# A change to a kernel

A Trainium2 kernel in raw Bass. Each change is traced through the code before it is run; then its result is given, and at the end why.

## The inputs

The reference program's inputs, by name, type and shape:

~~~text
x: float32 [1250, 512]
src: int32 [20000]
dst: int32 [20000]
L0_gnn_W1: float32 [512, 1024]
L0_gnn_att_src1: float32 [4, 256]
L0_gnn_att_dst1: float32 [4, 256]
L0_gnn_b1: float32 [1024]
L0_gnn_W2: float32 [1024, 1024]
L0_gnn_att_src2: float32 [4, 256]
L0_gnn_att_dst2: float32 [4, 256]
L0_gnn_b2: float32 [1024]
L0_gnn_fcW: float32 [1024, 512]
L0_gnn_fcb: float32 [512]
L0_ffn_gate_w: float32 [8, 512]
L0_ffn_gate_b: float32 [8]
L0_ffn_w1: float32 [8, 512, 2048]
L0_ffn_b1: float32 [8, 2048]
L0_ffn_w2: float32 [8, 2048, 512]
L0_ffn_b2: float32 [8, 512]
~~~

## The kernel

This version passes the check below. Parts that the changes do not touch are left out, as marked.

~~~python
import numpy as np
from contextlib import ExitStack
import concourse.bass as bass
from concourse import mybir
from concourse.bass import ds
N, E = 1250, 20000
D, HEADS, HID, C1 = 512, 4, 256, 1024
NE, TOPK, FF = 8, 2, 2048
CAP = int(1.2 * N / NE)
SLOPE, EPS_LN, EPS_SM = 0.2, 1e-5, 1e-16
P = 125
NT = N // P
HALF = 5 * P
HX = HID + 1
FCB = (7, 0, 1)
CE = 125
NCH = E // CE
CR = NCH // 2
GC = 4
NG = NCH // GC
CAPP = 188
TS = CAPP // 2
SLOTS = NE * CAPP
ROW = D + 4
PARTS = 3 * NE
BIG = 2.0 ** 64
BATCHES = ((0, 5), (5, 8), (8, NT))
NO_SLOT = SLOTS
FM = FF // 128
KD = D // 128
KC = C1 // 128
MASKED = 1e30
CNT_W = 512
ATTS = 5
RING = 5
SMALL = 1980
SIDE = 5 * 512
SIDES = 8 * HEADS + 2
def program(nc, x, src, dst, W1, as1, ad1, b1, W2, as2, ad2, b2, fcW, fcb,
            gate_w, gate_b, w1, mb1, w2, mb2, out):
    dt, ALU, ACT, AX = mybir.dt, mybir.AluOpType, mybir.ActivationFunctionType, mybir.AxisListType
    f32, bf16, f16, i32, i16 = dt.float32, dt.bfloat16, dt.float16, dt.int32, dt.int16
    xg = nc.dram_tensor("xg", [SLOTS, ROW], f32, kind="Internal").ap()
    with ExitStack() as ctx:
        def sb(name, shape, d=f32):
            return ctx.enter_context(nc.sbuf_tensor(name, shape, d))
        def sem(name):
            return ctx.enter_context(nc.semaphore(name))
        areaA = sb("areaA", [128, NT * HEADS * HX])
        areaB = sb("areaB", [128, KC * N])
        areaC = sb("areaC", [128, NT * N])
        areaW = sb("areaW", [128, KC * C1])
        def view(area, at, n, d=f32):
            size = {f32: 1, i32: 1}.get(d, 2)
            cols = -(-n // size)
            v = area[:, at:at + cols]
            return (v if d == f32 else v.bitcast(d))[:, 0:n], at + cols
        a = 0
        wideI, a = view(areaA, a, 2 * N - P, bf16)
        iotaN, a = view(areaA, a, N, f16)
        edgeT, a = view(areaA, a, 2 * NCH)
        ohS, a = view(areaA, a, GC * N, bf16)
        ohD, a = view(areaA, a, GC * 126, bf16)
        ctmp, a = view(areaA, a, 2 * N)
        assert a <= NT * HEADS * HX
        a = 0
        edgeI, a = view(areaB, KD * C1, 4 * CE, i32)
        edgeF, a = view(areaB, a, 4 * CE)
        grpI, a = view(areaB, a, GC * CE, i32)
        grpF, a = view(areaB, a, GC * CE)
        ohS = ohS.rearrange("p (g n) -> p g n", g=GC)
        ohD = ohD.rearrange("p (g n) -> p g n", g=GC)
        ctmp = ctmp.rearrange("p (g n) -> p g n", g=2)
        edgeI = edgeI.rearrange("p (g n) -> p g n", g=4)
        edgeF = edgeF.rearrange("p (g n) -> p g n", g=4)
        hx = areaA[:, :].rearrange("p (t h c) -> p t h c", t=NT, h=HEADS)
# ... lines 77 to 80 left out
        CT, _ = view(areaC, 0, NT * N, i16)
        mask, _ = view(areaC, NT * N // 2, NT * N, bf16)
        CT = CT.rearrange("p (t n) -> p t n", t=NT)
# ... lines 84 to 113 left out
        WSZ = KD * FF
# ... lines 115 to 119 left out
        work = sb("work", [128, (4 + RING) * HALF + 5 * HX + 512])
        att_bc = work[:, 0:2 * C1].rearrange("p (a c) -> p a c", a=2)
        watt = work[:, 2 * C1:(2 + ATTS) * C1].rearrange("p (a c) -> p a c", a=ATTS)
        ring = work[:, 0:(4 + RING) * HALF].rearrange("p (r n) -> p r n", r=4 + RING)
        rbc = [[ring[:, 0], ring[:, 1]], [ring[:, 2], ring[:, 3]]]
        pring = ring[:, 4:4 + RING]
        osum = work[:, (4 + RING) * HALF:(4 + RING) * HALF + 5 * HX].rearrange("p (t c) -> p t c", t=5)
        a = 4 * C1
        gmm, a = view(work, a, 2)
        gdiag, a = view(work, a, 2 * NG)
        gup, a = view(work, a, NG)
        gdn, a = view(work, a, NG)
        hit, a = view(work, a, NG)
        hit2, a = view(work, a, NG)
        hitv, a = view(work, a, 2 * NG)
        zrow, a = view(work, a, ROW)
        gdiag = gdiag.rearrange("p (a g) -> p a g", a=2)
        hitv = hitv.rearrange("p (a g) -> p a g", a=2)
        prod = work[:, (4 + RING) * HALF + 5 * HX:]
        junkb = work[:, (4 + RING) * HALF:(4 + RING) * HALF + N].bitcast(bf16).rearrange("p (b n) -> p b n", b=2)
        x2 = work[:, 0:NT * D].rearrange("p (t d) -> p t d", t=NT)
        identF = sb("identF", [128, 128])
        identB = sb("identB", [128, 128], bf16)
# ... lines 143 to 153 left out
        def sm(n, d=f32):
            nonlocal s
            v, s = view(small, s, n, d)
            return v
# ... lines 158 to 174 left out
        ones = sm(128)
        tlo = sm(1)
        thi = sm(1)
        bnd = sm(4)
        tri10 = sm(NT)
        bndI = sm(NT, i32)
# ... lines 181 to 195 left out
        vrow = areaA[:, 9400:9400 + 128]
        vrow2 = areaA[:, 9528:9528 + 128]
        vrow3 = areaA[:, 9656:9656 + D]
        PS = ctx.enter_context(nc.psum_tensor("PS", [128, 8 * 512], f32))
        def bank(b, n=512, p=128, at=0):
            return PS[0:p, 512 * b + at:512 * b + at + n]
        (l_edge, l_grp, l_x, l_W1, l_att0, l_att1, l_W2, l_fcW, l_v1, l_v2, l_v3, l_fcb, l_gb, l_zero,
         l_outs) = [sem("l_" + n) for n in
                    "edge grp x W1 att0 att1 W2 fcW v1 v2 v3 fcb gb zero outs".split()]
        l_xr = [sem("l_x0"), sem("l_x1")]
        (pool_const, edge_f, grp_f, edge_T, edge_cols, g_bc, g_cols, g_rows, g_ready, v_T, v_cols) = [
            sem(n) for n in ("pool_const edge_f grp_f edge_T edge_cols g_bc g_cols g_rows g_ready v_T v_cols").split()]
        var_eps, std, xn_ready, xn_T, xnT_ready = [sem(n) for n in "var_eps std xn_ready xn_T xnT_ready".split()]
        oh_ready, oh_free, c_done, ctmp_ready, mask_ready, c_T, ct_ready = [
            sem(n) for n in "oh_ready oh_free c_done ctmp_ready mask_ready c_T ct_ready".split()]
        watt_ready, watt_used, wa_ready = [sem(n) for n in "watt_ready watt_used wa_ready".split()]
        rows_mm, rows_ready, cols_T, cols_ready, mbc, m_tile, h_mm, h_ready, r_cols, r_T, rowsR_ready = [
            sem(n) for n in
# ... lines 214 to 235 left out
        CONST = {n: i + 1 for i, n in enumerate("ones tlo thi gup gdn tri10 iotaN eiota lowE lowP sel hx number".split())}
        dve_step, act_step, pool_step = sem("dve_step"), sem("act_step"), sem("pool_step")
        class Steps:
            def __init__(self, eng, sm_):
                self.eng, self.sem, self.n = eng, sm_, 0
            def link(self, ins):
                ins.then_inc(self.sem, 1)
                self.n = self.n + 1
                self.eng.wait_ge(self.sem, self.n)
        def groups_of(eng, t):
            v = eng.value_load(bndI[0:1, ds(t, 1)], min_val=0, max_val=CNT_W * 64 * NG - 1)
            lo = v & (CNT_W - 1)
            return lo, lo + ((v // CNT_W) & 63), v // (CNT_W * 64) - lo
        def settle(eng):
            eng.sem_inc(settled, 1)
        block = ctx.enter_context(nc.Block())
        @block.sync
        def _(sp):
            sp.dma_start(edgeI[0:CR, 0:2, :], src.rearrange("(r p k) -> p r k", r=2, p=CR)).then_inc(l_edge, 16)
            sp.dma_start(edgeI[0:CR, 2:4, :], dst.rearrange("(r p k) -> p r k", r=2, p=CR)).then_inc(l_edge, 16)
            sp.dma_start(grpI[0:NG, :], dst.rearrange("(g k) -> g k", g=NG)).then_inc(l_grp, 16)
            sp.dma_start(xs[0:P, :, :], x.rearrange("(t p) d -> p t d", p=P)).then_inc(l_x, 16)
            sp.dma_start(W1s[:, :, :], W1.rearrange("(k p) c -> p k c", p=128)).then_inc(l_W1, 16)
            sp.dma_start(vrow, mb1.rearrange("e (m p) -> (e m) p", p=128)).then_inc(l_v1, 16)
            sp.dma_start(vrow2[0:32, :], mb2.rearrange("e (m p) -> (e m) p", p=128)).then_inc(l_v2, 16)
            sp.dma_start(vrow2[32:40, :], b1.rearrange("(m p) -> m p", p=128)).then_inc(l_v2, 16)
            sp.dma_start(vrow2[40:48, :], b2.rearrange("(m p) -> m p", p=128)).then_inc(l_v2, 16)
            sp.dma_start(vrow3[0:NE, :], gate_w).then_inc(l_v3, 16)
            sp.dma_start(gb_bc[0:P, :], gate_b.rearrange("(a e) -> a e", a=1).to_broadcast([P, NE])).then_inc(l_gb, 16)
            sp.wait_ge(zeros_ready, 1)
            sp.dma_start(xg[0:12 * 124, :].rearrange("(p t) d -> p t d", t=12),
                         zrow[0:124, :].unsqueeze(1).to_broadcast([124, 12, ROW])).then_inc(l_zero, 16)
            sp.dma_start(xg[12 * 124:SLOTS, :], zrow[0:SLOTS - 12 * 124, :]).then_inc(l_zero, 16)
            sp.wait_ge(xn_T, NT)
            sp.dma_start(W2s[:, :, :], W2.rearrange("(k p) c -> p k c", p=128)).then_inc(l_W2, 16)
            sp.wait_ge(h_mm, 2 * 2 * NT)
            sp.dma_start(fcWs[:, :, :], fcW.rearrange("(k p) c -> p k c", p=128)).then_inc(l_fcW, 16)
            sp.wait_ge(sums, 5 * 2 * 2 * HEADS)
            sp.dma_start(fcb_bc[0:P, :], fcb.rearrange("(a e) -> a e", a=1).to_broadcast([P, D])).then_inc(l_fcb, 16)
            for t in range(NT):
                if t >= 2:
                    sp.wait_ge(xr_used, t - 1)
                sp.dma_start(xring[0:P, t % 2, :], x[P * t:P * t + P, :]).then_inc(l_xr[t % 2], 16)
            w1_v = w1.rearrange("e (k p) c -> e p k c", p=128)
            w2_v = w2.rearrange("e (k p) c -> e p k c", p=128)
            sp.dma_start(w1s[0][:, :, :], w1_v[0]).then_inc(w1_in[0], 16)
            sp.wait_ge(fc_mm, NT)
            sp.dma_start(w2s[0][:, :, :], w2_v[0]).then_inc(w2_in[0], 16)
            sp.dma_start(w1s[1][:, :, :], w1_v[1]).then_inc(w1_in[1], 16)
            for t in range(NT):
                sp.wait_ge(var2, t + 1)
                sp.dma_start(out[P * t:P * t + P, :], x2[0:P, t, :]).then_inc(l_outs, 16)
            sp.wait_ge(scat, 16 * 2 * NT)
            def load_rows(e, par):
                sp.dma_start(xr[0:TS, par, :, :],
                             xg[ds(e * CAPP, CAPP), :].rearrange("(t p) d -> p t d", p=TS)).then_inc(xr_in[par], 16)
            load_rows(0, 0)
            load_rows(1, 1)
            sp.dma_start(w2s[1][:, :, :], w2_v[1]).then_inc(w2_in[1], 16)
            with sp.Fori(0, NE // 2 - 1) as q:
                for par in range(2):
                    e = q * 2 + par
                    sp.wait_ge(gate_ready, e + 1)
                    settle(sp)
                    sp.wait_ge(xg_T, 2 * e + 2)
                    settle(sp)
                    load_rows(e + 2, par)
                    sp.wait_ge(up_mm, FM * e + FM)
                    sp.dma_start(w1s[par][:, :, :], w1_v[ds(e + 2, 1)].rearrange("a p k c -> p (a k) c")).then_inc(w1_in[par], 16)
                    sp.wait_ge(dn_mm, 4 * e + 4)
                    sp.dma_start(w2s[par][:, :, :], w2_v[ds(e + 2, 1)].rearrange("a p k c -> p (a k) c")).then_inc(w2_in[par], 16)
        @block.gpsimd
        def _(pool):
# ... lines 309 to 313 left out
            g.memset(maskedC[:], MASKED)
            g.memset(ones[:], 1.0).then_inc(pool_const, 1)
            g.iota(tlo[0:NT, :], pattern=[[0, 1]], base=0, channel_multiplier=P,
                   allow_small_or_imprecise_dtypes=True).then_inc(pool_const, 1)
            g.iota(thi[0:NT, :], pattern=[[0, 1]], base=P - 1, channel_multiplier=P,
                   allow_small_or_imprecise_dtypes=True).then_inc(pool_const, 1)
            g.iota(gup[0:NT, :], pattern=[[1, NG]], base=1, channel_multiplier=0,
                   allow_small_or_imprecise_dtypes=True).then_inc(pool_const, 1)
            g.iota(gdn[0:NT, :], pattern=[[-1, NG]], base=NG, channel_multiplier=0,
                   allow_small_or_imprecise_dtypes=True).then_inc(pool_const, 1)
            st.link(g.memset(tri10[0:NT, :], 1.0))
            g.affine_select(out=tri10[0:NT, :], in_=tri10[0:NT, :], compare_op=ALU.is_gt, fill=0.0, base=0,
                            pattern=[[1, NT]], channel_multiplier=-1).then_inc(pool_const, 1)
            g.iota(iotaN[:, :], pattern=[[1, N]], base=0, channel_multiplier=0,
                   allow_small_or_imprecise_dtypes=True).then_inc(pool_const, 1)
            pool.wait_ge(pool_const, CONST["iotaN"])
            g.memset(zrow[:, :], 0.0).then_inc(zeros_ready, 1)
            for i, av in enumerate((as1, ad1)):
                pool.dma_start(att_bc[:, i, :], av.rearrange("(a h) c -> a (h c)", a=1).to_broadcast([128, C1]))\
                    .then_inc(l_att0, 16)
            g.iota(eiota[:, :], pattern=[[1, NE]], base=0, channel_multiplier=0,
                   allow_small_or_imprecise_dtypes=True).then_inc(pool_const, 1)
            st.link(g.memset(lowE[:, :, :], 1.0))
            g.affine_select(out=lowE[:, :, :], in_=lowE[:, :, :], compare_op=ALU.is_gt, fill=0.0, base=0,
                            pattern=[[1, NE], [-1, NE]], channel_multiplier=0).then_inc(pool_const, 1)
            st.link(g.memset(lowP[:, :], 1.0))
            g.affine_select(out=lowP[:, :], in_=lowP[:, :], compare_op=ALU.is_gt, fill=0.0, base=0,
                            pattern=[[-1, P]], channel_multiplier=1).then_inc(pool_const, 1)
            st.link(g.memset(sel[:, :, :], 0.0))
            for i in range(3):
                ins = g.affine_select(out=sel[:, :, :], in_=sel[:, :, :], compare_op=ALU.not_equal, fill=1.0,
                                      base=-8 * i, pattern=[[-1, 9], [0, P]], channel_multiplier=1)
                if i < 2:
                    st.link(ins)
            ins.then_inc(pool_const, 1)
            pool.wait_ge(l_att0, 32)
            pool.wait_ge(l_W1, 16)
            pool.wait_ge(g_ready, 1)
            pool.wait_ge(l_zero, 32)
            for n in range(2 * KD):
                if n >= ATTS:
# ... lines 355 to 357 left out
            pool.wait_ge(c_T, 3 * NT)
            pool.wait_ge(v_cols, 3)
            pool.wait_ge(mask_ready, NT)
            g.memset(hx[:, :, :, HID:HX], 1.0).then_inc(pool_const, 1)
            def products(k):
                for q in range(4):
                    i, c = q // 2, q % 2
                    pool.wait_ge(watt_used, 2 * KD + 4 * k + q)
                    settle(pool)
                    g.tensor_tensor(out=prod, in0=W2s[:, ds(k, 1), 512 * c:512 * c + 512].rearrange("p a n -> p (a n)"),
                                    in1=att2[:, i, 512 * c:512 * c + 512], op=ALU.mult).then_inc(watt_ready, 1)
            pool.wait_ge(h_mm, 2 * NT)
            for i, av in enumerate((as2, ad2)):
                pool.dma_start(att2[:, i, :], av.rearrange("(a h) c -> a (h c)", a=1).to_broadcast([128, C1]))\
                    .then_inc(l_att1, 16)
            pool.wait_ge(l_att1, 32)
            pool.wait_ge(l_W2, 16)
            with pool.Fori(0, KC) as k:
                products(k)
            pool.wait_ge(l_fcb, 16)
            pool.wait_ge(side_mm, 2 * SIDES)
            for t in range(NT):
# ... lines 380 to 382 left out
            g.iota(xn2[0:P, :, D:D + 1], pattern=[[-P, NT], [0, 1]], base=N, channel_multiplier=-1,
                   allow_small_or_imprecise_dtypes=True).then_inc(pool_const, 1)
            pool.wait_ge(l_zero, 32)
            for n, (t0, t1) in enumerate(BATCHES):
# ... lines 387 to 417 left out
        def _(act):
            sc = nc.scalar
            def counts_out(t, par, first):
                act.wait_ge(c_done, t + 1)
                if not first:
                    act.wait_ge(c_T, 3 * t - 3)
                settle(act)
                sc.activation(mask[0:P, ds(t, 1), :].rearrange("p a n -> p (a n)"), PS[0:P, 1536 * par:1536 * par + N],
                              ACT.Relu, scale=-MASKED, bias=maskedC[0:P, :]).then_inc(mask_ready, 1)
                sc.activation(ctmp[0:P, par, :], PS[0:P, 1536 * par:1536 * par + N], ACT.Copy).then_inc(ctmp_ready, 1)
            def counts_T_out(t, par):
                for q in range(3):
                    b = (4, 4, 2)[q]
                    act.wait_ge(c_T, 3 * t + q + 1)
                    sc.activation(CT[0:P, 4 * q:4 * q + b, ds(t * P, P)],
                                  bank(6 + q % 2, b * P, P).rearrange("p (b n) -> p b n", b=b),
                                  ACT.Copy).then_inc(ct_ready, 1)
# ... lines 435 to 455 left out
                def h_out(l_, t, c):
                    n = 2 * NT * l_ + 2 * t + c
                    act.wait_ge(h_mm, n + 1)
                    if n == 0:
                        act.wait_ge(pool_const, CONST["hx"])
                    sc.activation(hx[0:P, t, 2 * c:2 * c + 2, 0:HID],
                                  bank(7 - c, 512, P).rearrange("p (h n) -> p h n", h=2), ACT.Copy).then_inc(h_ready, 1)
# ... lines 463 to 466 left out
                def parts_out(n_):
                    act.wait_ge(r_T, n_)
                    for q in range(3):
                        n = (500, 500, 250)[q]
                        sc.activation(rows3[:, 500 * q:500 * q + n], bank(q, n, PARTS), ACT.Copy).then_inc(rowsR_ready, 1)
# ... lines 472 to 490 left out
                def side(n, kind, half, h, base=SIDE):
                    act.wait_ge(side_mm, n + 1)
                    settle(act)
                    if kind < 2:
                        ins = sc.activation(rbc[half][kind][0:P, :], PS[0:P, base:base + HALF], ACT.Copy)
                    else:
                        src_ = PS[:, base:base + 640].rearrange("p (t n) -> p t n", t=5)[:, :, 0:P]
                        k = 2 * h + kind - 2
                        dst_ = featT[:, ds(k, 1), HALF * half:HALF * half + HALF].rearrange("p a (t n) -> p (a t) n", t=5)
                        ins = sc.activation(dst_, src_, ACT.Relu, bias=bcol[:, ds(k, 1)])
                    ins.then_inc(side_out, 1)
                s0 = SIDES * l
                def sums_out(b, u, first):
                    if not first:
                        act.wait_ge(side_mm, s0 + 4 * u)
                    for it in (1, 3):
                        act.wait_ge(sums, b * 5 - 4 + it)
                        sc.activation(osum[0:P, it, :], bank(it, HX, P), ACT.Copy).then_inc(o_act, 1)
# ... lines 509 to 581 left out
            def expert(e, par):
                for q in range(2):
                    act.wait_ge(xg_T, 2 * e + q + 1)
                    sc.activation(xgT[:, par, 2 * q:2 * q + 2, :],
                                  bank(q, 2 * CAPP).rearrange("p (k n) -> p k n", k=2), ACT.Copy).then_inc(xgT_ready, 1)
                for m in range(FM):
                    act.wait_ge(up_mm, e * FM + m + 1)
                    settle(act)
                    sc.activation(hT[:, m, :], bank(2 + m % 2, CAPP), ACT.Gelu,
                                  bias=b1cols[:, ds(e * FM + m, 1)]).then_inc(up_ready, 1)
            with act.Fori(0, NE // 2) as q:
                for par in range(2):
                    expert(q * 2 + par, par)
        @block.vector
        def _(dve):
            v = nc.vector
            st = Steps(dve, dve_step)
            v.memset(wideI[:, :], 0.0).then_inc(wide_ready, 1)
            dve.wait_ge(wide_ready, 1)
            dve.wait_ge(pool_const, CONST["ones"])
            v.tensor_copy(wideI[:, N - P:N - P + 128], identF[:, :]).then_inc(wide_ready, 1)
            v.tensor_copy(identB[:, :], identF[:, :]).then_inc(wide_ready, 1)
            dve.wait_ge(l_grp, 16)
            st.link(v.tensor_copy(grpF[0:NG, :], grpI[0:NG, :]))
            dve.wait_ge(l_edge, 32)
            v.tensor_copy(edgeF[0:CR, :, :], edgeI[0:CR, :, :]).then_inc(edge_f, 1)
            v.tensor_reduce(out=gmm[0:NG, 0:1], in_=grpF[0:NG, :], axis=AX.X, op=ALU.min)
            st.link(v.tensor_reduce(out=gmm[0:NG, 1:2], in_=grpF[0:NG, :], axis=AX.X, op=ALU.max))
            dve.wait_ge(pool_const, CONST["gdn"])
            v.tensor_scalar(gdiag[0:NG, 0, :], identF[0:NG, 0:NG], gmm[0:NG, 0:1], None, ALU.mult)
            v.tensor_scalar(gdiag[0:NG, 1, :], identF[0:NG, 0:NG], gmm[0:NG, 1:2], None, ALU.mult).then_inc(g_cols, 1)
            dve.wait_ge(edge_T, 1)
            v.tensor_copy(edgeT[0:CE, :], bank(0, 2 * NCH, CE)).then_inc(edge_cols, 1)
            dve.wait_ge(g_bc, 1)
            v.tensor_scalar(hit[0:NT, :], bank(1, NG, NT), thi[0:NT, :], None, ALU.is_le)
            st.link(v.tensor_scalar(hit2[0:NT, :], bank(1, NG, NT, NG), tlo[0:NT, :], None, ALU.is_ge))
            st.link(v.tensor_tensor(out=hit[0:NT, :], in0=hit[0:NT, :], in1=hit2[0:NT, :], op=ALU.mult))
            v.tensor_tensor(out=hitv[0:NT, 0, :], in0=hit[0:NT, :], in1=gup[0:NT, :], op=ALU.mult)
            st.link(v.tensor_tensor(out=hitv[0:NT, 1, :], in0=hit[0:NT, :], in1=gdn[0:NT, :], op=ALU.mult))
            v.tensor_reduce(out=bnd[0:NT, 1:2], in_=hitv[0:NT, 0, :], axis=AX.X, op=ALU.max)
            st.link(v.tensor_reduce(out=bnd[0:NT, 0:1], in_=hitv[0:NT, 1, :], axis=AX.X, op=ALU.max))
            v.tensor_scalar(bnd[0:NT, 0:1], bnd[0:NT, 0:1], -1.0, float(NG), ALU.mult, ALU.add)
            st.link(v.tensor_scalar(bnd[0:NT, 1:2], bnd[0:NT, 1:2], 1.0, None, ALU.max))
            st.link(v.tensor_scalar(bnd[0:NT, 3:4], bnd[0:NT, 1:2], -1.0, None, ALU.add))
            st.link(v.tensor_tensor(out=bnd[0:NT, 0:1], in0=bnd[0:NT, 0:1], in1=bnd[0:NT, 3:4], op=ALU.min))
            st.link(v.tensor_tensor(out=bnd[0:NT, 2:3], in0=bnd[0:NT, 1:2], in1=bnd[0:NT, 0:1], op=ALU.subtract))
            st.link(v.tensor_scalar(bnd[0:NT, 3:4], bnd[0:NT, 0:1], 64.0, None, ALU.mult))
            st.link(v.tensor_tensor(out=bnd[0:NT, 3:4], in0=bnd[0:NT, 3:4], in1=bnd[0:NT, 2:3], op=ALU.add))
            v.tensor_scalar(bnd[0:NT, 3:4], bnd[0:NT, 3:4], float(CNT_W), None, ALU.mult).then_inc(g_rows, 1)
            dve.wait_ge(g_rows, 2)
            v.tensor_copy(bndI[0:1, :], bank(1, NT, 1, 256)).then_inc(g_ready, 1)
            dve.wait_ge(pool_const, CONST["iotaN"])
            dve.wait_ge(g_ready, 1)
            def onehots(t):
                lo, hi, shift = groups_of(dve, t)
                with dve.Fori(lo, hi) as r:
                    g = nc.s_assert_within(r + shift, 0, NG - 1)
                    for k in range(GC):
                        dve.wait_ge(oh_free, r * GC + k + 1)
                        v.tensor_scalar(ohD[0:CE, k, 0:P], iotaN[0:CE, ds(t * P, P)],
                                        edgeT[0:CE, ds(g * GC + (NCH + k), 1)], None, ALU.is_equal)
                        v.tensor_scalar(ohS[0:CE, k, :], iotaN[0:CE, :],
                                        edgeT[0:CE, ds(g * GC + k, 1)], None, ALU.is_equal).then_inc(oh_ready, 1)
            def att2_sums(k, q):
                i, c = q // 2, q % 2
                dve.wait_ge(watt_ready, 2 * KD + 4 * k + q + 1)
                v.tensor_reduce(out=wa[1][:, ds(k, 1), 4 * i + 2 * c:4 * i + 2 * c + 2],
                                in_=prod.rearrange("p (h c) -> p h c", h=2).unsqueeze(1), axis=AX.X,
                                op=ALU.add).then_inc(watt_used, 1)
            def att_sums(n):
                dve.wait_ge(watt_ready, n + 1)
                v.tensor_reduce(out=wa[0][:, n // 2, 4 * (n % 2):4 * (n % 2) + 4],
                                in_=watt[:, n % ATTS, :].rearrange("p (h c) -> p h c", h=HEADS),
                                axis=AX.X, op=ALU.add).then_inc(watt_used, 1)
            dve.wait_ge(edge_cols, 1)
            onehots(0)
            dve.wait_ge(l_x, 16)
            for t in range(NT):
                ins = v.bn_stats(out=stat[0:P, t, :], in_=xs[0:P, t, :])
# ... lines 661 to 665 left out
            v.tensor_scalar(nmean[0:P, :], mv[0:P, :, 0], -1.0, None, ALU.mult)
            dve.wait_ge(v_T, 3)
            v.tensor_copy(b1cols[:, :], bank(6, 128)).then_inc(v_cols, 1)
            v.tensor_copy(vcols[:, :], bank(6, 48, 128, 128)).then_inc(v_cols, 1)
            v.tensor_copy(gwT[:, :, :], bank(6, KD * NE, 128, 256).rearrange("p (k e) -> p k e", k=KD)).then_inc(v_cols, 1)
            dve.wait_ge(std, 1)
            v.reciprocal(rstd[0:P, :], sd[0:P, :]).then_inc(ln_ready, 1)
# ... lines 673 to 678 left out
            def layer(l):
# ... lines 680 to 683 left out
                def in_parts():
                    for i in range(2):
                        st.link(v.tensor_copy(colsB[0:P], rr[0:P]))
                        v.tensor_copy(cols3[0:P, :, i, :], colsB[0:P])
                        st.link(v.tensor_tensor(out=rr[0:P], in0=rr[0:P], in1=colsB[0:P], op=ALU.subtract))
                    v.tensor_copy(cols3[0:P, :, 2, :], rr[0:P]).then_inc(r_cols, 1)
# ... lines 690 to 694 left out
                for h in range(HEADS):
                    dve.wait_ge(mbc, HEADS * l + h + 1)
                    for t in range(NT):
                        n = (HEADS * l + h) * NT + t
# ... lines 699 to 715 left out
                def weights(b, j, half):
                    dve.wait_ge(exp_ready, b * NT + j + 1)
                    p = pring[0:P, j % RING, :]
                    v.tensor_tensor(out=p, in0=p, in1=CT[0:P, j, HALF * half:HALF * half + HALF],
                                    op=ALU.mult).then_inc(p_ready, 1)
                def sums_out(b, u, first):
                    if not first:
                        dve.wait_ge(side_mm, s0 + 4 * u)
                    for it in (0, 2, 4):
                        dve.wait_ge(sums, b * 5 - 4 + it)
                        v.tensor_copy(osum[0:P, it, :], bank(it, HX, P)).then_inc(o_dve, 1)
                def divide(b):
                    dve.wait_ge(o_dve, 3 * b)
                    dve.wait_ge(o_act, 2 * b)
                    v.tensor_scalar(rsum[0:P, 0, :], osum[0:P, :, HID], EPS_SM, None, ALU.add).then_inc(s_eps, 1)
                    dve.wait_ge(s_eps, b)
                    v.reciprocal(rsum[0:P, 1, :], rsum[0:P, 0, :]).then_inc(s_inv, 1)
                    dve.wait_ge(s_inv, b)
                    v.tensor_tensor(out=osum[0:P, :, 0:HID], in0=osum[0:P, :, 0:HID],
                                    in1=rsum[0:P, 1, :].unsqueeze(2).to_broadcast([P, 5, HID]), op=ALU.mult).then_inc(o_norm, 1)
# ... lines 736 to 777 left out
            def over_tiles(col):
                return col.unsqueeze(1).to_broadcast([P, NT, NE])
            def over_experts(col):
                return col.unsqueeze(2).to_broadcast([P, NT, NE])
# ... lines 782 to 827 left out
            def slots(t0, t1):
                dve.wait_ge(cnt_used, 2 * t1)
                c = [cnt[0:P, a_, :, t0:t1] for a_ in range(3)]
                kp, ee = keep[0:P, :, t0:t1], e2[0:P, :, t0:t1]
                st.link(v.tensor_tensor(out=c[0], in0=c[0], in1=c[1], op=ALU.add))
                st.link(v.tensor_tensor(out=c[0], in0=c[0], in1=c[2], op=ALU.add))
                v.tensor_scalar(kp, c[0], float(CAP), None, ALU.is_lt)
                st.link(v.tensor_scalar(ee, ee, float(CAPP), float(-NO_SLOT), ALU.mult, ALU.add))
                st.link(v.tensor_tensor(out=c[0], in0=c[0], in1=ee, op=ALU.add))
                st.link(v.tensor_tensor(out=c[0], in0=c[0], in1=kp, op=ALU.mult))
                v.tensor_scalar(slotI[0:P, :, t0:t1], c[0], float(NO_SLOT), None, ALU.add).then_inc(slots_ready, 1)
            st.link(v.memset(cnt[0:P, :, :, :], 0.0))
            for i in range(2 * NT):
# ... lines 841 to 851 left out
                v.scalar_tensor_tensor(out=junk2[0:P, i % 2, :], in0=row[:, P * t:P * t + P], scalar=own, in1=lowP[0:P, :],
                                       op0=ALU.is_equal, op1=ALU.mult,
                                       accum_out=cnt[0:P, 2, k, t:t + 1]).then_inc(cnt_used, 1)
                if (t + 1) in [t1 for _, t1 in BATCHES] and k == 1:
                    slots(*BATCHES[[t1 for _, t1 in BATCHES].index(t + 1)])
            def expert(e, par, q, first):
                dve.wait_ge(xr_in[par], q * 16 + 16)
                last = xr[0:TS, par, :, :]
                v.tensor_scalar(idxI[0:TS, par, :], last[:, :, D], -1.0, float(N), ALU.mult, ALU.add).then_inc(idx_ready, 1)
                v.tensor_scalar(gate[0:TS, 2, :], last[:, :, D + 3], eiota[0:TS, ds(e, 1)], None,
                                ALU.is_equal).then_inc(meta_step, 1)
                dve.wait_ge(meta_step, 3 * e + 1)
                v.tensor_scalar(gate[0:TS, 3, :], gate[0:TS, 2, :], 0.0, None, ALU.is_equal)
# ... lines 865 to 882 left out
            def rows_out(e, par, d):
                dve.wait_ge(y_T, e * KD + d + 1)
                for t in range(2):
                    o = er[0:TS, par, t, 128 * d:128 * d + 128]
                    ins = v.scalar_tensor_tensor(out=o, in0=bank(6 + d % 2, 128, TS, 128 * t), scalar=gate[0:TS, par, t:t + 1],
                                                 in1=o, op0=ALU.mult, op1=ALU.add)
                ins.then_inc(er_ready, 1)
# ... lines 890 to 895 left out
        def _(pe):
            te = nc.tensor
            pe.sem_inc(oh_free, GC)
            pe.wait_ge(pool_const, CONST["ones"])
            def transpose(o, i_, n, k=None):
                return te.transpose(o, i_, identF[0:n, 0:n])
            pe.wait_ge(edge_f, 1)
            for i in range(4):
                ins = transpose(bank(0, CR, CE, CR * i), edgeF[0:CR, i, :], CR)
            ins.then_inc(edge_T, 1)
            pe.wait_ge(g_cols, 1)
            te.matmul(bank(1, 2 * NG, NT), ones[0:NG, 0:NT], gdiag[0:NG, :, :].rearrange("p a g -> p (a g)"),
                      start=True, stop=True).then_inc(g_bc, 1)
            pe.wait_ge(pool_const, CONST["tri10"])
            pe.wait_ge(g_rows, 1)
            eye = identF[0:NT, 0:NT]
            te.matmul(bank(1, NT, 1, 256), bnd[0:NT, 2:3], tri10[0:NT, 0:NT], start=True, stop=False)
            te.matmul(bank(1, NT, 1, 256), bnd[0:NT, 3:4], eye, start=False, stop=True).then_inc(g_rows, 1)
            pe.wait_ge(wide_ready, 3)
            pe.wait_ge(g_ready, 1)
            pe.wait_ge(edge_cols, 1)
            COLS = ((0, 512), (512, 1024), (1024, N))
            def counts(t, par, first):
                if not first:
                    pe.wait_ge(ctmp_ready, t - 1)
                lo, hi, _ = groups_of(pe, t)
                for c, (a0, a1) in enumerate(COLS):
                    te.matmul(bank(3 * par + c, a1 - a0, P), identB[0:P, 0:P],
                              wideI[0:P, ds(N - P - t * P + a0, a1 - a0)], start=True, stop=False)
                with pe.Fori(lo, hi) as r:
                    for k in range(GC):
                        n = r * GC + k
                        pe.wait_ge(oh_ready, n + 1)
                        for c, (a0, a1) in enumerate(COLS):
                            ins = te.matmul(bank(3 * par + c, a1 - a0, P), ohD[0:CE, k, 0:P], ohS[0:CE, k, a0:a1],
                                            start=False, stop=False)
                        ins.then_inc(oh_free, 1)
                for c in range(3):
                    ins = te.matmul(bank(3 * par + c, 1, P), wideI[0:P, 0:P], wideI[0:P, 0:1], start=False, stop=True)
                ins.then_inc(c_done, 1)
            def counts_T(t, par, first=False):
                pe.wait_ge(ctmp_ready, t + 1)
                for q in range(3):
                    if q == 2:
                        pe.wait_ge(ct_ready, 3 * t + 1)
                    elif q == 0 and not first:
                        pe.wait_ge(ct_ready, 3 * t)
                    for b in range((4, 4, 2)[q]):
                        j = 4 * q + b
                        ins = transpose(bank(6 + q % 2, P, P, P * b), ctmp[0:P, par, P * j:P * j + P], P)
                    ins.then_inc(c_T, 1)
            counts(0, 0, True)
            pe.wait_ge(l_v1, 16)
            transpose(bank(6, 128), vrow, 128).then_inc(v_T, 1)
            pe.wait_ge(l_v2, 48)
            transpose(bank(6, 48, 128, 128), vrow2[0:48, :], 48).then_inc(v_T, 1)
            pe.wait_ge(l_v3, 16)
            for k in range(KD):
                ins = transpose(bank(6, NE, 128, 256 + NE * k), vrow3[0:NE, 128 * k:128 * k + 128], NE)
            ins.then_inc(v_T, 1)
            counts(1, 1, True)
            pe.wait_ge(v_cols, 3)
            counts_T(0, 0, True)
            with pe.Fori(1, NT // 2) as q:
# ... lines 960 to 972 left out
            def layer(l):
                K = (KD, KC)[l]
                F = (xnT, featT)[l]
                Wl = (W1s, W2s)[l]
                if l == 0:
                    pe.wait_ge(ct_ready, 3 * NT)
                    pe.wait_ge(l_W1, 16)
                else:
                    pe.wait_ge(side_out, SIDES)
                def h_part(l_, t, c):
                    n = 2 * NT * l_ + 2 * t + c
                    if n >= 2:
                        pe.wait_ge(h_ready, n - 1)
                    Kh, Fh, Wh = (KD, KC)[l_], (xnT, featT)[l_], (W1s, W2s)[l_]
                    for k in range(Kh):
                        ins = te.matmul(bank(7 - c, 512, P), Fh[:, k, P * t:P * t + P], Wh[:, k, 512 * c:512 * c + 512],
                                        start=k == 0, stop=k == Kh - 1)
                    ins.then_inc(h_mm, 1)
# ... lines 991 to 1005 left out
                def spread(h):
                    if h >= 2:
                        pe.wait_ge(m_tile, (HEADS * l + h - 1) * NT)
                    for c, (a0, a1) in enumerate(COLS):
                        ins = te.matmul(bank(3 * (h % 2) + c, a1 - a0, P), sel[:, h, :], rows3[:, a0:a1], start=True, stop=True)
                    ins.then_inc(mbc, 1)
                def parts_T(n):
                    pe.wait_ge(r_cols, n)
                    for t in range(NT):
                        ins = transpose(bank(t // 4, P, PARTS, P * (t % 4)), cols3[0:P, t, :, :].rearrange("p a r -> p (a r)"), P)
                    ins.then_inc(r_T, 1)
# ... lines 1017 to 1116 left out
            def fc(t):
                if t >= 3:
                    pe.wait_ge(var2, t - 2)
                for k in range(KC):
                    ins = te.matmul(bank(FCB[t % 3], D, P), featT[:, k, P * t:P * t + P], fcWs[:, k, :], start=k == 0, stop=k == KC - 1)
                ins.then_inc(fc_mm, 1)
# ... lines 1123 to 1125 left out
            def tokens_T(t):
                pe.wait_ge(xn2_ready, t + 1)
                if t >= 2:
                    pe.wait_ge(xn2T_ready, t - 1)
                for k in range(KD):
                    ins = transpose(bank(2 + t % 2, P, 128, P * k), xn2[0:P, t, 128 * k:128 * k + 128], P)
                ins.then_inc(xn2_T, 1)
            def logits(t):
                pe.wait_ge(xn2T_ready, t + 1)
                for k in range(KD):
                    ins = te.matmul(bank(4, NE, P, NE * t), xn2T[:, t % 2, k, :], gwT[:, k, :], start=k == 0, stop=k == KD - 1)
                ins.then_inc(lg_mm, 1)
# ... lines 1138 to 1197 left out
            def y_rows(e, par, d, first):
                pe.wait_ge(y_ready, e * KD + d + 1)
                if not (first and par == 0 and d < 2):
                    pe.wait_ge(er_ready, e * KD + d - 1)
                for t in range(2):
                    ins = te.transpose(bank(6 + d % 2, 128, TS, 128 * t), yT[:, d % 2, TS * t:TS * t + TS], identF[:, :])
                ins.then_inc(y_T, 1)
# ... lines 1205 to 1209 left out
_INS = ["x", "src", "dst", "L0_gnn_W1", "L0_gnn_att_src1", "L0_gnn_att_dst1", "L0_gnn_b1", "L0_gnn_W2",
        "L0_gnn_att_src2", "L0_gnn_att_dst2", "L0_gnn_b2", "L0_gnn_fcW", "L0_gnn_fcb", "L0_ffn_gate_w",
        "L0_ffn_gate_b", "L0_ffn_w1", "L0_ffn_b1", "L0_ffn_w2", "L0_ffn_b2"]
def kernel(**inputs):
    import concourse.bacc as _bacc
    from concourse.bass_utils import run_bass_kernel_spmd as _run
    nc = _bacc.Bacc("TRN2", target_bir_lowering=False, num_devices=1)
    arrays, args = {}, []
    for name in _INS:
        a = np.ascontiguousarray(inputs[name])
        arrays["in_" + name] = a
        args.append(nc.dram_tensor("in_" + name, a.shape, mybir.dt.from_np(a.dtype), kind="ExternalInput").ap())
    args.append(nc.dram_tensor("out_x", (N, D), mybir.dt.float32, kind="ExternalOutput").ap())
    program(nc, *args)
    return _run(nc, [arrays], core_ids=[0]).results[0]["out_x"]
~~~

## The check

Each version is built for the chip and then run in the instruction-level simulator with its race detector on. The run must end, and the outputs must be finite and agree with the reference within bounds. A version can fail by a data race, a semaphore race, a deadlock, NaN or inf, wrong values, a read of memory that it has not written, or a refusal by the build. The simulator fills memory that was never written with NaN and refuses most reads of bytes that still belong to an earlier tile.

## Change 1, to the kernel above

~~~diff
--- before.py
+++ after.py
@@ -16,8 +16,9 @@
 CE = 125
 NCH = E // CE
 CR = NCH // 2
-GC = 4
-NG = NCH // GC
+GC = 6
+STEPS = -(-NCH // GC)
+NCHP = STEPS * GC
 CAPP = 188
 TS = CAPP // 2
 SLOTS = NE * CAPP
@@ -58,16 +59,14 @@
         a = 0
         wideI, a = view(areaA, a, 2 * N - P, bf16)
         iotaN, a = view(areaA, a, N, f16)
-        edgeT, a = view(areaA, a, 2 * NCH)
+        edgeT, a = view(areaA, a, 2 * NCHP)
         ohS, a = view(areaA, a, GC * N, bf16)
         ohD, a = view(areaA, a, GC * 126, bf16)
         ctmp, a = view(areaA, a, 2 * N)
-        assert a <= NT * HEADS * HX
+        assert a <= 9400
         a = 0
         edgeI, a = view(areaB, KD * C1, 4 * CE, i32)
         edgeF, a = view(areaB, a, 4 * CE)
-        grpI, a = view(areaB, a, GC * CE, i32)
-        grpF, a = view(areaB, a, GC * CE)
         ohS = ohS.rearrange("p (g n) -> p g n", g=GC)
         ohD = ohD.rearrange("p (g n) -> p g n", g=GC)
         ctmp = ctmp.rearrange("p (g n) -> p g n", g=2)
@@ -125,15 +124,17 @@
         pring = ring[:, 4:4 + RING]
         osum = work[:, (4 + RING) * HALF:(4 + RING) * HALF + 5 * HX].rearrange("p (t c) -> p t c", t=5)
         a = 4 * C1
-        gmm, a = view(work, a, 2)
-        gdiag, a = view(work, a, 2 * NG)
-        gup, a = view(work, a, NG)
-        gdn, a = view(work, a, NG)
-        hit, a = view(work, a, NG)
-        hit2, a = view(work, a, NG)
-        hitv, a = view(work, a, 2 * NG)
+        gmm, a = view(work, a, 4)
+        gdiag, a = view(work, a, 4 * CR)
+        gup, a = view(work, a, NCH)
+        gdn, a = view(work, a, NCH)
+        hit, a = view(work, a, NCH)
+        hit2, a = view(work, a, NCH)
+        hitv, a = view(work, a, 2 * NCH)
+        gstep, a = view(work, a, STEPS)
+        gjunk, a = view(work, a, STEPS)
         zrow, a = view(work, a, ROW)
-        gdiag = gdiag.rearrange("p (a g) -> p a g", a=2)
+        gdiag = gdiag.rearrange("p (a g) -> p a g", a=4)
         hitv = hitv.rearrange("p (a g) -> p a g", a=2)
         prod = work[:, (4 + RING) * HALF + 5 * HX:]
         junkb = work[:, (4 + RING) * HALF:(4 + RING) * HALF + N].bitcast(bf16).rearrange("p (b n) -> p b n", b=2)
@@ -199,12 +200,12 @@
         PS = ctx.enter_context(nc.psum_tensor("PS", [128, 8 * 512], f32))
         def bank(b, n=512, p=128, at=0):
             return PS[0:p, 512 * b + at:512 * b + at + n]
-        (l_edge, l_grp, l_x, l_W1, l_att0, l_att1, l_W2, l_fcW, l_v1, l_v2, l_v3, l_fcb, l_gb, l_zero,
+        (l_edge, l_x, l_W1, l_att0, l_att1, l_W2, l_fcW, l_v1, l_v2, l_v3, l_fcb, l_gb, l_zero,
          l_outs) = [sem("l_" + n) for n in
-                    "edge grp x W1 att0 att1 W2 fcW v1 v2 v3 fcb gb zero outs".split()]
+                    "edge x W1 att0 att1 W2 fcW v1 v2 v3 fcb gb zero outs".split()]
         l_xr = [sem("l_x0"), sem("l_x1")]
-        (pool_const, edge_f, grp_f, edge_T, edge_cols, g_bc, g_cols, g_rows, g_ready, v_T, v_cols) = [
-            sem(n) for n in ("pool_const edge_f grp_f edge_T edge_cols g_bc g_cols g_rows g_ready v_T v_cols").split()]
+        (pool_const, edge_f, edge_T, edge_cols, g_bc, g_cols, g_rows, g_ready, v_T, v_cols) = [
+            sem(n) for n in ("pool_const edge_f edge_T edge_cols g_bc g_cols g_rows g_ready v_T v_cols").split()]
         var_eps, std, xn_ready, xn_T, xnT_ready = [sem(n) for n in "var_eps std xn_ready xn_T xnT_ready".split()]
         oh_ready, oh_free, c_done, ctmp_ready, mask_ready, c_T, ct_ready = [
             sem(n) for n in "oh_ready oh_free c_done ctmp_ready mask_ready c_T ct_ready".split()]
@@ -242,10 +243,10 @@
                 ins.then_inc(self.sem, 1)
                 self.n = self.n + 1
                 self.eng.wait_ge(self.sem, self.n)
-        def groups_of(eng, t):
-            v = eng.value_load(bndI[0:1, ds(t, 1)], min_val=0, max_val=CNT_W * 64 * NG - 1)
+        def steps_of(eng, t):
+            v = eng.value_load(bndI[0:1, ds(t, 1)], min_val=0, max_val=CNT_W * 64 * NCHP - 1)
             lo = v & (CNT_W - 1)
-            return lo, lo + ((v // CNT_W) & 63), v // (CNT_W * 64) - lo
+            return lo, lo + ((v // CNT_W) & 63), v // (CNT_W * 64) - lo * GC
         def settle(eng):
             eng.sem_inc(settled, 1)
         block = ctx.enter_context(nc.Block())
@@ -253,7 +254,6 @@
         def _(sp):
             sp.dma_start(edgeI[0:CR, 0:2, :], src.rearrange("(r p k) -> p r k", r=2, p=CR)).then_inc(l_edge, 16)
             sp.dma_start(edgeI[0:CR, 2:4, :], dst.rearrange("(r p k) -> p r k", r=2, p=CR)).then_inc(l_edge, 16)
-            sp.dma_start(grpI[0:NG, :], dst.rearrange("(g k) -> g k", g=NG)).then_inc(l_grp, 16)
             sp.dma_start(xs[0:P, :, :], x.rearrange("(t p) d -> p t d", p=P)).then_inc(l_x, 16)
             sp.dma_start(W1s[:, :, :], W1.rearrange("(k p) c -> p k c", p=128)).then_inc(l_W1, 16)
             sp.dma_start(vrow, mb1.rearrange("e (m p) -> (e m) p", p=128)).then_inc(l_v1, 16)
@@ -317,10 +317,12 @@
                    allow_small_or_imprecise_dtypes=True).then_inc(pool_const, 1)
             g.iota(thi[0:NT, :], pattern=[[0, 1]], base=P - 1, channel_multiplier=P,
                    allow_small_or_imprecise_dtypes=True).then_inc(pool_const, 1)
-            g.iota(gup[0:NT, :], pattern=[[1, NG]], base=1, channel_multiplier=0,
+            g.iota(gup[0:NT, :], pattern=[[1, NCH]], base=1, channel_multiplier=0,
                    allow_small_or_imprecise_dtypes=True).then_inc(pool_const, 1)
-            g.iota(gdn[0:NT, :], pattern=[[-1, NG]], base=NG, channel_multiplier=0,
+            g.iota(gdn[0:NT, :], pattern=[[-1, NCH]], base=NCH, channel_multiplier=0,
                    allow_small_or_imprecise_dtypes=True).then_inc(pool_const, 1)
+            g.iota(gstep[0:NT, :], pattern=[[GC, STEPS]], base=0, channel_multiplier=0,
+                   allow_small_or_imprecise_dtypes=True)
             st.link(g.memset(tri10[0:NT, :], 1.0))
             g.affine_select(out=tri10[0:NT, :], in_=tri10[0:NT, :], compare_op=ALU.is_gt, fill=0.0, base=0,
                             pattern=[[1, NT]], channel_multiplier=-1).then_inc(pool_const, 1)
@@ -601,47 +603,53 @@
             dve.wait_ge(pool_const, CONST["ones"])
             v.tensor_copy(wideI[:, N - P:N - P + 128], identF[:, :]).then_inc(wide_ready, 1)
             v.tensor_copy(identB[:, :], identF[:, :]).then_inc(wide_ready, 1)
-            dve.wait_ge(l_grp, 16)
-            st.link(v.tensor_copy(grpF[0:NG, :], grpI[0:NG, :]))
+            v.memset(edgeT[0:CE, :], -1.0)
             dve.wait_ge(l_edge, 32)
             v.tensor_copy(edgeF[0:CR, :, :], edgeI[0:CR, :, :]).then_inc(edge_f, 1)
-            v.tensor_reduce(out=gmm[0:NG, 0:1], in_=grpF[0:NG, :], axis=AX.X, op=ALU.min)
-            st.link(v.tensor_reduce(out=gmm[0:NG, 1:2], in_=grpF[0:NG, :], axis=AX.X, op=ALU.max))
+            dve.wait_ge(edge_f, 1)
+            v.tensor_reduce(out=gmm[0:CR, 0:2], in_=edgeF[0:CR, 2:4, :], axis=AX.X, op=ALU.min)
+            st.link(v.tensor_reduce(out=gmm[0:CR, 2:4], in_=edgeF[0:CR, 2:4, :], axis=AX.X, op=ALU.max))
             dve.wait_ge(pool_const, CONST["gdn"])
-            v.tensor_scalar(gdiag[0:NG, 0, :], identF[0:NG, 0:NG], gmm[0:NG, 0:1], None, ALU.mult)
-            v.tensor_scalar(gdiag[0:NG, 1, :], identF[0:NG, 0:NG], gmm[0:NG, 1:2], None, ALU.mult).then_inc(g_cols, 1)
+            for i in range(4):
+                ins = v.tensor_scalar(gdiag[0:CR, i, :], identF[0:CR, 0:CR], gmm[0:CR, i:i + 1], None, ALU.mult)
+            ins.then_inc(g_cols, 1)
             dve.wait_ge(edge_T, 1)
-            v.tensor_copy(edgeT[0:CE, :], bank(0, 2 * NCH, CE)).then_inc(edge_cols, 1)
+            v.tensor_copy(edgeT[0:CE, :].rearrange("p (a n) -> p a n", a=2)[:, :, 0:NCH],
+                          bank(0, 2 * NCH, CE).rearrange("p (a n) -> p a n", a=2)).then_inc(edge_cols, 1)
             dve.wait_ge(g_bc, 1)
-            v.tensor_scalar(hit[0:NT, :], bank(1, NG, NT), thi[0:NT, :], None, ALU.is_le)
-            st.link(v.tensor_scalar(hit2[0:NT, :], bank(1, NG, NT, NG), tlo[0:NT, :], None, ALU.is_ge))
+            v.tensor_scalar(hit[0:NT, :], bank(1, NCH, NT), thi[0:NT, :], None, ALU.is_le)
+            st.link(v.tensor_scalar(hit2[0:NT, :], bank(1, NCH, NT, NCH), tlo[0:NT, :], None, ALU.is_ge))
             st.link(v.tensor_tensor(out=hit[0:NT, :], in0=hit[0:NT, :], in1=hit2[0:NT, :], op=ALU.mult))
             v.tensor_tensor(out=hitv[0:NT, 0, :], in0=hit[0:NT, :], in1=gup[0:NT, :], op=ALU.mult)
             st.link(v.tensor_tensor(out=hitv[0:NT, 1, :], in0=hit[0:NT, :], in1=gdn[0:NT, :], op=ALU.mult))
             v.tensor_reduce(out=bnd[0:NT, 1:2], in_=hitv[0:NT, 0, :], axis=AX.X, op=ALU.max)
             st.link(v.tensor_reduce(out=bnd[0:NT, 0:1], in_=hitv[0:NT, 1, :], axis=AX.X, op=ALU.max))
-            v.tensor_scalar(bnd[0:NT, 0:1], bnd[0:NT, 0:1], -1.0, float(NG), ALU.mult, ALU.add)
+            v.tensor_scalar(bnd[0:NT, 0:1], bnd[0:NT, 0:1], -1.0, float(NCH), ALU.mult, ALU.add)
             st.link(v.tensor_scalar(bnd[0:NT, 1:2], bnd[0:NT, 1:2], 1.0, None, ALU.max))
             st.link(v.tensor_scalar(bnd[0:NT, 3:4], bnd[0:NT, 1:2], -1.0, None, ALU.add))
             st.link(v.tensor_tensor(out=bnd[0:NT, 0:1], in0=bnd[0:NT, 0:1], in1=bnd[0:NT, 3:4], op=ALU.min))
-            st.link(v.tensor_tensor(out=bnd[0:NT, 2:3], in0=bnd[0:NT, 1:2], in1=bnd[0:NT, 0:1], op=ALU.subtract))
+            st.link(v.tensor_tensor(out=bnd[0:NT, 3:4], in0=bnd[0:NT, 1:2], in1=bnd[0:NT, 0:1], op=ALU.subtract))
+            st.link(v.tensor_scalar(gjunk[0:NT, :], gstep[0:NT, :], bnd[0:NT, 3:4], None, ALU.is_lt, ALU.add,
+                                    accum_out=bnd[0:NT, 2:3]))
+            st.link(v.tensor_scalar(bnd[0:NT, 1:2], bnd[0:NT, 2:3], float(-GC), float(NCHP), ALU.mult, ALU.add))
+            st.link(v.tensor_tensor(out=bnd[0:NT, 0:1], in0=bnd[0:NT, 0:1], in1=bnd[0:NT, 1:2], op=ALU.min))
             st.link(v.tensor_scalar(bnd[0:NT, 3:4], bnd[0:NT, 0:1], 64.0, None, ALU.mult))
             st.link(v.tensor_tensor(out=bnd[0:NT, 3:4], in0=bnd[0:NT, 3:4], in1=bnd[0:NT, 2:3], op=ALU.add))
             v.tensor_scalar(bnd[0:NT, 3:4], bnd[0:NT, 3:4], float(CNT_W), None, ALU.mult).then_inc(g_rows, 1)
             dve.wait_ge(g_rows, 2)
-            v.tensor_copy(bndI[0:1, :], bank(1, NT, 1, 256)).then_inc(g_ready, 1)
+            v.tensor_copy(bndI[0:1, :], bank(1, NT, 1, 384)).then_inc(g_ready, 1)
             dve.wait_ge(pool_const, CONST["iotaN"])
             dve.wait_ge(g_ready, 1)
             def onehots(t):
-                lo, hi, shift = groups_of(dve, t)
+                lo, hi, shift = steps_of(dve, t)
                 with dve.Fori(lo, hi) as r:
-                    g = nc.s_assert_within(r + shift, 0, NG - 1)
+                    c = nc.s_assert_within(r * GC + shift, 0, NCHP - GC)
                     for k in range(GC):
                         dve.wait_ge(oh_free, r * GC + k + 1)
                         v.tensor_scalar(ohD[0:CE, k, 0:P], iotaN[0:CE, ds(t * P, P)],
-                                        edgeT[0:CE, ds(g * GC + (NCH + k), 1)], None, ALU.is_equal)
+                                        edgeT[0:CE, ds(c + (NCHP + k), 1)], None, ALU.is_equal)
                         v.tensor_scalar(ohS[0:CE, k, :], iotaN[0:CE, :],
-                                        edgeT[0:CE, ds(g * GC + k, 1)], None, ALU.is_equal).then_inc(oh_ready, 1)
+                                        edgeT[0:CE, ds(c + k, 1)], None, ALU.is_equal).then_inc(oh_ready, 1)
             def att2_sums(k, q):
                 i, c = q // 2, q % 2
                 dve.wait_ge(watt_ready, 2 * KD + 4 * k + q + 1)
@@ -904,13 +912,13 @@
                 ins = transpose(bank(0, CR, CE, CR * i), edgeF[0:CR, i, :], CR)
             ins.then_inc(edge_T, 1)
             pe.wait_ge(g_cols, 1)
-            te.matmul(bank(1, 2 * NG, NT), ones[0:NG, 0:NT], gdiag[0:NG, :, :].rearrange("p a g -> p (a g)"),
+            te.matmul(bank(1, 2 * NCH, NT), ones[0:CR, 0:NT], gdiag[0:CR, :, :].rearrange("p a g -> p (a g)"),
                       start=True, stop=True).then_inc(g_bc, 1)
             pe.wait_ge(pool_const, CONST["tri10"])
             pe.wait_ge(g_rows, 1)
             eye = identF[0:NT, 0:NT]
-            te.matmul(bank(1, NT, 1, 256), bnd[0:NT, 2:3], tri10[0:NT, 0:NT], start=True, stop=False)
-            te.matmul(bank(1, NT, 1, 256), bnd[0:NT, 3:4], eye, start=False, stop=True).then_inc(g_rows, 1)
+            te.matmul(bank(1, NT, 1, 384), bnd[0:NT, 2:3], tri10[0:NT, 0:NT], start=True, stop=False)
+            te.matmul(bank(1, NT, 1, 384), bnd[0:NT, 3:4], eye, start=False, stop=True).then_inc(g_rows, 1)
             pe.wait_ge(wide_ready, 3)
             pe.wait_ge(g_ready, 1)
             pe.wait_ge(edge_cols, 1)
@@ -918,7 +926,7 @@
             def counts(t, par, first):
                 if not first:
                     pe.wait_ge(ctmp_ready, t - 1)
-                lo, hi, _ = groups_of(pe, t)
+                lo, hi, _ = steps_of(pe, t)
                 for c, (a0, a1) in enumerate(COLS):
                     te.matmul(bank(3 * par + c, a1 - a0, P), identB[0:P, 0:P],
                               wideI[0:P, ds(N - P - t * P + a0, a1 - a0)], start=True, stop=False)
~~~

### Trace

1. The diff, hunk by hunk.
- Constants: `GC` 4 to 6, `STEPS` = 27, `NCHP` = 162; `NG` goes.
- areaA: `edgeT`, `ohS`, `ohD` widen, and the bound becomes 9400. areaB: `grpI`, `grpF` go.
- work: `gmm`, `gdiag`, `gup`, `gdn`, `hit`, `hit2`, `hitv` widen; `gstep`, `gjunk` are new; `zrow` moves.
- Semaphores `l_grp` and `grp_f` go. `groups_of` becomes `steps_of`.
- Sync: the `grpI` load goes.
- GpSimd: `gup`, `gdn` lengthen, and a `gstep` iota comes without an increment.
- Vector: a memset of `edgeT`, reductions over `edgeF`, four diagonals, a strided copy, step counts through `gstep`, and a readback at bank 1 column 384.
- PE: a 320-column broadcast with 80 contraction rows, prefix matmuls at column 384, and `steps_of`.

2. Does areaA still fit below `vrow` at 9400? `wideI` takes 1188 columns (2375 bf16), `iotaN` 625, `edgeT` 324, `ohS` 3750, `ohD` 378, `ctmp` 2500. The sum is 8765. The new assert holds.

3. Do the work views collide with `watt`? They start at 4096 and take 4 + 320 + 4*160 + 320 + 27 + 27 + 516 = 1854, ending at 5950. `watt` slots 2 and 3 cover 4096 to 6144, so a second slot is now overlapped. GpSimd reaches the products only after `pool.wait_ge(g_ready, 1)` and `pool.wait_ge(l_zero, 32)`. The `g_ready` copy is behind every Vector use of these views and `l_zero` ends the reads of `zrow`. Those waits close the reuse.

4. Are the chunk columns in the right order? `edgeF[0:CR, 2:4, :]` has dst chunk 80r + p at [p, r]. The minima fill `gmm` columns 0 and 1, the maxima 2 and 3. `gdiag` flattened gives minima of chunks 0..159 in columns 0..159 and maxima in 160..319, which match `bank(1, NCH, NT)` and `bank(1, NCH, NT, NCH)`. The 320 fp32 columns use 1280 bytes of the 2 KiB bank. The prefix group at 384..393 is disjoint. Its `start=True` clears bits of the bank and not data, as the Trainium skill's PSUM page states, and it also runs after `g_rows`, when `hit` and `hit2` are already made.

5. Is the removed `l_grp` wait missed? The group reductions now read `edgeF`, which is written after `dve.wait_ge(l_edge, 32)`, and `dve.wait_ge(edge_f, 1)` stands between that copy and the reductions. The loss is closed.

6. Does the padding in `edgeT` hold? The memset puts -1 in all 324 columns. The copy fills 0..159 and 162..321, leaving 160, 161, 322 and 323 at -1, which equals no node number. The dst one-hot reads `c + 162 + k` and the src one reads `c + k`. The memset is followed in the same queue by the copy that increments `edge_f`, and Vector waits on it before the later overwrite; ScalarE and VectorE queues are strict FIFO. Closed.

7. Do the step numbers hold? With `lo` = 0 and 17 chunks, `gstep` values 0, 6, 12 are below 17, giving 3 steps. A tile ending at chunk 160 with 17 chunks starts at 143; the cap is 162 - 18 = 144, so the start stays 143 and the last step reads 155..160, including one pad. With 160 chunks there are 27 steps and start 0, whose last step begins at 156 = `NCHP - GC`. An extra chunk in a step adds nothing to a tile it does not hit, since its dst match is zero. The packed value is below 162*64*512 = 5308416, under 2^24. The prefix is at most 10*27 = 270, under 512, and the step field at most 27, under 64.

8. Do the ring credits agree? `pe.sem_inc(oh_free, GC)` now gives 6. Vector waits for `r * GC + k + 1`: on r = 0, values 1..6 pass; r = 1, k = 0 waits for 7, which needs PE to have freed slot 0. PE waits for `oh_ready` at `n + 1` with n = 6r + k. For r = 10, k = 3 both count 64. `shift` is the start chunk minus `lo*6`, so `r * GC + shift` yields start, start + 6 and so on. No deadlock follows here.

9. Who writes `gstep`, and what orders it before its reader? The writer is GpSimd, `g.iota(gstep[0:NT, :], pattern=[[GC, STEPS]], ...)`, placed after the `gdn` iota, and it has no `then_inc`. The reader is Vector, `v.tensor_scalar(gjunk[0:NT, :], gstep[0:NT, :], bnd[0:NT, 3:4], ...)`. Vector's last wait on GpSimd before it is `dve.wait_ge(pool_const, CONST["gdn"])`, that is 5: ones, tlo, thi, gup, gdn. The fifth increment is made by the instruction before the `gstep` iota, so it says nothing of that iota.

10. Could another chain close it? `edge_T` comes from PE after `ones` and `edge_f`. `g_bc` comes from PE after `g_cols`, with no further GpSimd wait between. PE waits for `CONST["tri10"]` = 6 only after it has issued the `g_bc` matmul; its answer is the second `g_rows`, which Vector waits for after the `gstep` read. `dve.wait_ge(pool_const, CONST["iotaN"])` is later still. The `st.link` behind the tri10 memset makes GpSimd wait on `pool_step`, not Vector. The edge loads are issued by sync before its `zeros_ready` wait. So every `dve_step` link and cross-engine wait before the read leaves the iota unordered. The engines have separate streams synchronised only through semaphores, by the Trainium skill's architecture page.

11. Would it show as unwritten memory instead? The iota is one short instruction following the fifth increment, while Vector still goes through the diagonals, the PE broadcast and about ten linked operations. The bytes are likely in place in time, so the values are likely right. The lack of order remains on every schedule.

12. Are the operands legal? `accum_out` of the new `tensor_scalar` is a [10, 1] column of `bnd`, in SBUF with fp32. The reduction to [80, 2] and the copy from PSUM to SBUF stay on Vector; GpSimd touches no PSUM. The Trainium skill does not say how this accumulating form treats an absent second scalar, so this remains a small unknown for the build.

13. The chunk order, spaces, counters and padding close. The one fault is certain by the printed waits: the write of `gstep` on GpSimd and its read on Vector with nothing between. The race detector is expected to report it as a data race, ahead of any effect on values.

Verdict before the run: it fails with a data race (chance of passing: 5 in 100).

### Result

The version failed with a data race.

~~~text
RaceCondition: Single-core race (core 0)
READ(work) without proper synchronization with prior op WRITE(work) which is Pool instruction #14, but this READ is only synchronized with Pool instructions through #13.
Prior Instruction I-208 :  PL Iota out=[dt.float32@work_set+5380:[[7422, 10], [1, 27]]] pattern=[[6, 27]] base=0 channel_multiplier=0 
Current Instruction I-2329 : DVE TensorScalarPtr wait:S[dve_step]>=9 out=[dt.float32@work_set+5407:[[7422, 10], [1, 27]], dt.float32@small_set+845:[[1980, 10], [1, 1]]] in=[dt.float32@work_set+5380:[[7422, 10], [1, 27]], dt.float32@small_set+846:[[1980, 10], [1, 1]]] op0=AluOpType.is_lt reverse0=False op1=AluOpType.add reverse1=False apply_transpose=False is_tensor_scalar_addr=False is_scalar_tensor_tensor=False is_tensor_tensor_scan=False negate_second_output=False  update:S[dve_step]++1
~~~

## Trying a fix

Step 9 found this fault. The WRITE is Pool instruction #14, the `gstep` iota to `work` at 5380; the READ is the Vector operation with `accum_out`, waiting only on `dve_step` >= 9. Pool order reaches #13, the `gdn` iota. A repair can signal the new iota's completion and make Vector wait for it.

~~~diff
--- before.py
+++ after.py
@@ -235,5 +235,5 @@
         zeros_ready, wide_ready, ln_ready, xc_ready = [
             sem(n) for n in "zeros_ready wide_ready ln_ready xc_ready".split()]
-        CONST = {n: i + 1 for i, n in enumerate("ones tlo thi gup gdn tri10 iotaN eiota lowE lowP sel hx number".split())}
+        CONST = {n: i + 1 for i, n in enumerate("ones tlo thi gup gdn gstep tri10 iotaN eiota lowE lowP sel hx number".split())}
         dve_step, act_step, pool_step = sem("dve_step"), sem("act_step"), sem("pool_step")
         class Steps:
@@ -323,5 +323,5 @@
                    allow_small_or_imprecise_dtypes=True).then_inc(pool_const, 1)
             g.iota(gstep[0:NT, :], pattern=[[GC, STEPS]], base=0, channel_multiplier=0,
-                   allow_small_or_imprecise_dtypes=True)
+                   allow_small_or_imprecise_dtypes=True).then_inc(pool_const, 1)
             st.link(g.memset(tri10[0:NT, :], 1.0))
             g.affine_select(out=tri10[0:NT, :], in_=tri10[0:NT, :], compare_op=ALU.is_gt, fill=0.0, base=0,
@@ -610,5 +610,5 @@
             v.tensor_reduce(out=gmm[0:CR, 0:2], in_=edgeF[0:CR, 2:4, :], axis=AX.X, op=ALU.min)
             st.link(v.tensor_reduce(out=gmm[0:CR, 2:4], in_=edgeF[0:CR, 2:4, :], axis=AX.X, op=ALU.max))
-            dve.wait_ge(pool_const, CONST["gdn"])
+            dve.wait_ge(pool_const, CONST["gstep"])
             for i in range(4):
                 ins = v.tensor_scalar(gdiag[0:CR, i, :], identF[0:CR, 0:CR], gmm[0:CR, i:i + 1], None, ALU.mult)
~~~

The iota now makes the sixth `pool_const` increment, and Vector waits for six before the diagonals and therefore before the `gstep` read. Every later name in `CONST` moves up by one together with its increment, so the printed waits still match. A left-out wait written as a bare number would break, though named ones are likely. The accumulating form, the padded last step and the wider ring are still unproved beyond this point, but their arithmetic closes, so passing is likely. Chance of passing: 84 in 100.

The patched version passed the check.

The run confirms that the signalled iota and the moved wait close the fault, and that the renumbered `CONST` builds and runs; it was not run on a chip. It shows that the renumbering broke no left-out wait that the check covers; it does not show that all of them use names, since a bare number would only be one increment weaker and need not fail. This cures the fault and keeps the whole change. Vector now waits for `gstep` ahead of the four diagonals, which do not read it. No other printed place needs mending.

## Why change 1 failed

Engines run independently and meet only through semaphores, by the Trainium skill's architecture page, and a wait vouches for nothing issued after the increment it counts. Before the change, `gup` and `gdn` were the last Pool constants that this part of Vector's chain read, and a wait for 5 covered both. A chip has the same hazard: a read before the iota lands can give wrong step counts. How often was not measured; the instructions between suggest seldom, which is a guess.

The trace in hindsight. The forecast was right. Step 9 decided it by pairing the unsignalled iota with the wait for 5; step 10 ruled out `edge_T`, `g_bc`, the second `g_rows` and the `pool_step` link. Recounted: 8765 columns, 1854 ending at 5950, 162*64*512 = 5308416, and nine links before the read where step 11 says "about ten". Step 12's doubt about the accumulating form with an absent second scalar is settled as to build and simulator, since the patched version passes with it. Step 11's guess that the bytes are in place in time is not settled for a chip. Step 3 leans on the product loop, whose lines are partly left out.

To carry over. When a change adds a constant written on one engine without an increment, find the consumer's waits before the read that reach that engine, directly or through another engine, and check that at least one rests on an increment by a compute instruction or an explicit drain of that engine at or after the new write.
